# A change to a kernel

A Trainium2 kernel in raw Bass. Each change is traced through the code before it is run; then its result is given, and at the end why.

## The inputs

From the reference program:

~~~python
kernel_name = 'mk_metaformer_d1_conv_nhwc768_r4_23c597'
~~~

The reference program's inputs, by name, type and shape:

~~~text
x: float32 [2, 48, 48, 192]
L0_conv_registers: float32 [16, 192]
L0_conv_qkv_w: float32 [576, 192]
L0_conv_qkv_b: float32 [576]
L0_conv_out_w: float32 [192, 192]
L0_conv_out_b: float32 [192]
L0_ffn_gate_w: float32 [16, 192]
L0_ffn_w1: float32 [16, 512, 192]
L0_ffn_w2: float32 [16, 192, 512]
L0_ffn_w3: float32 [16, 512, 192]
L0_ffn_sw1: float32 [1024, 192]
L0_ffn_sw2: float32 [192, 1024]
L0_ffn_sw3: float32 [1024, 192]
~~~

## The kernel

This version passes the check below. Parts that the changes do not touch are left out, as marked.

~~~python
import itertools
import concourse.bass as bass
from concourse import mybir
from contextlib import ExitStack
def metaformer_block(nc, x, kv_reg_t, wqk, bqk, wv, bv, wo, bo, gate_t, w13a, w13b, w2, sw13, sw2,
                     ident, tri, mask_q, mask_k, token_ids, iota_e, iota_s, list_init, out):
    f32, bf16, i32 = mybir.dt.float32, mybir.dt.bfloat16, mybir.dt.int32
    ALU, ACT, AX = mybir.AluOpType, mybir.ActivationFunctionType, mybir.AxisListType
    ds = bass.ds
    D, SIDE, NB = 192, 48, 12
    BAND = 8 * SIDE
    T = NB * BAND
    NT = T // 128
    QR, QC, HALO = 8, 16, 3
    KR, KC = QR + 2 * HALO, QC + 2 * HALO
    NREG, H, E = 16, 12, 16
    NKEY = KR * KC
    CH = 110
    KW = 3 * CH
    PADT = HALO * SIDE
    KC0 = [min(max(QC * c - HALO, 0), SIDE - KC) for c in range(3)]
    HD = 16
    WR = QR * KC
    Q_PART, K_PART = (0, 0, 0, 1, 1, 2), (0, 1, 2, 0, 1, 0)
    EX, INTER = 16, 512
    SINTER = 1024
    SLOTS = 2 * T // 128 + EX
    V8, AHEAD = 8, 7
    USED = (2 * T - EX) // 128 + EX
    STEPS = -(-USED // V8)
    XW = 256
    ctx = ExitStack()
    with ctx:
        def sem(name):
            return ctx.enter_context(nc.semaphore(name))
        def sems(name, n):
            return [sem(f"{name}{i}") for i in range(n)]
        q_dram = nc.dram_tensor("q_dram", (3, 2, 96, NT, 128), bf16).ap()
        k_dram = nc.dram_tensor("k_dram", (3, 2, 96, 3, (T // SIDE + 2 * HALO) * KC), bf16).ap()
        kreg_dram = nc.dram_tensor("kreg_dram", (3, 2, 96, NREG), bf16).ap()
        v_dram = nc.dram_tensor("v_dram", (T + 2 * PADT, D), f32).ap()
        xn_dram = nc.dram_tensor("xn_dram", (T + 128, XW), f32).ap()
        xt_dram = nc.dram_tensor("xt_dram", (D, T), f32).ap()
        acc_dram = nc.dram_tensor("acc_dram", (T + 128, D), f32).ap()
        list_dram = nc.dram_tensor("list_dram", (128 * SLOTS, 2), i32).ap()
        top = nc.sbuf_usable_end // 64 * 64 - 128
        cursor = [(nc.sbuf_base + 63) // 64 * 64]
        def place(name, shape, dt, at=None):
            size = 2 if dt == bf16 else 4
            for n in shape[1:]:
                size *= n
            size = (size + 31) // 32 * 32
            where = cursor[0] if at is None else at[0]
            t = nc.alloc_sbuf_tensor_at(name, shape, dt, offset=where)
            if at is None:
                cursor[0] += size
            else:
                at[0] += size
            return t
        wqk_sb = place("wqk_sb", [96, 2, 4, 96], f32)
        bqk_sb = place("bqk_sb", [96, 4], f32)
# ... lines 62 to 78 left out
        at = [arena]
        ksp = place("ksp", [120, 3, H, KW], bf16, at)
        qsp = place("qsp", [120, 3, H, 128], bf16, at)
        a_qf = place("a_qf", [96, 2, 2, BAND], f32, at)
        a_kf = place("a_kf", [96, 2, 2, BAND], f32, at)
        a_qr = place("a_qr", [96, 2, 2, 3, 128], f32, at)
        a_kr = place("a_kr", [96, 2, 3, 2, WR], f32, at)
# ... lines 86 to 92 left out
        at = [arena]
        w13a_sb = place("w13a_sb", [128, EX, 2, INTER], f32, at)
        w13b_sb = place("w13b_sb", [128, EX, INTER], f32, at)
        s_h = place("s_h", [128, 8, BAND], f32, at)
        s_sg = place("s_sg", [128, 2, BAND], f32, at)
        stage = at[0]
        assert qk_end <= stage
        at = [stage]
# ... lines 101 to 104 left out
        sums = place("sums", [128, 3, H], f32, at)
# ... lines 106 to 120 left out
        a_xn = place("a_xn", [128, 2, 3, D], f32, at)
        a_xnT = place("a_xnT", [96, 2, 2, BAND], f32, at)
        a_v = place("a_v", [128, 2, 3, D], f32, at)
        a_st = place("a_st", [128, 3, 6], f32, at)
# ... lines 125 to 131 left out
        at = [stage]
        w2_sb = place("w2_sb", [128, EX, 4, D], f32, at)
        after_w2 = at[0]
        at = [stage]
# ... lines 136 to 150 left out
        slot_f = place("slot_f", [128, SLOTS], f32, at)
        assert at[0] <= after_w2
        at = [after_w2]
        c_x2 = place("c_x2", [128, 3, D], f32, at)
        at = [max(b_end, at[0])]
        sw13a_sb = place("sw13a_sb", [128, 2, SINTER], f32, at)
        sw13b_sb = place("sw13b_sb", [128, SINTER], f32, at)
        sw2_sb = place("sw2_sb", [128, 8, D], f32, at)
        c_x = place("c_x", [128, 2, 2, BAND], f32, at)
        assert at[0] <= top, at[0]
        at = [max(b_end, after_w2)]
        xg = place("xg", [128, V8, XW], f32, at)
        xa = place("xa", [128, 2, 128], f32, at)
        xb1 = place("xb1", [128, 2, 128], f32, at)
        xb3 = place("xb3", [128, 2, 128], f32, at)
        m_sg = place("m_sg", [128, 2, INTER], f32, at)
        m_h = place("m_h", [128, 2, INTER], f32, at)
        m_hT = place("m_hT", [128, 2, INTER], f32, at)
        ys = place("ys", [128, V8, D], f32, at)
        assert at[0] <= nc.sbuf_usable_end
        ps = ctx.enter_context(nc.psum_tensor("ps", [128, 8, 512], f32))
        s_const = sem("s_const")
        s_zero = sem("s_zero")
        s_pad = sem("s_pad")
        r_ps = sem("r_ps")
        r_k = sem("r_k")
        r_kst = sem("r_kst")
        s_bq = sem("s_bq")
        s_ksp = sem("s_ksp")
        r_v = sem("r_v")
        r_vin = sem("r_vin")
        s_kpad = sem("s_kpad")
        a_xld = sems("a_xld", 2)
        a_var = sem("a_var")
        a_pow = sem("a_pow")
        b_var = sem("b_var")
        b_pow = sem("b_pow")
        s_half = sem("s_half")
        s_oz = sem("s_oz")
        a_norm = sem("a_norm")
        a_xTps = sem("a_xTps")
        a_xnTev = sem("a_xnTev")
        a_qps = sems("a_qps", 2)
        a_qev = sems("a_qev", 2)
        a_kps = sems("a_kps", 2)
        a_kev = sems("a_kev", 2)
        a_q1, a_q2, a_q3, a_qres = (sem(f"a_{n}") for n in ("q1", "q2", "q3", "qres"))
        a_k1, a_k2, a_k3, a_kres = (sem(f"a_{n}") for n in ("k1", "k2", "k3", "kres"))
        a_st1 = sems("a_st1", 2)
        a_st23 = sems("a_st23", 2)
        a_vps = sems("a_vps", 2)
        a_vev = sems("a_vev", 2)
        a_vst = sems("a_vst", 2)
        dve_s = sem("dve_s")
        b_qld = sems("b_qld", 3)
        b_kld = sems("b_kld", 3)
        b_xld = sems("b_xld", 3)
        b_xb = sem("b_xb")
        b_vld = sems("b_vld", 3)
        b_S = sems("b_S", 2)
        b_O = sems("b_O", 2)
        b_nm = sem("b_nm")
        b_exp = sems("b_exp", 2)
        b_T = sems("b_T", 2)
        b_TevD = sem("b_TevD")
        b_TevA = sem("b_TevA")
        b_rsum = sem("b_rsum")
        b_R = sem("b_R")
        b_oraw = sem("b_oraw")
        b_oTev = sem("b_oTev")
        b_Pps = sem("b_Pps")
        b_x2 = sem("b_x2")
        b_xn2 = sem("b_xn2")
        b_xTevD = sem("b_xTevD")
        b_xTevA = sem("b_xTevA")
        b_lg = sem("b_lg")
        b_x2st = sems("b_x2st", 3)
        b_xn2st = sems("b_xn2st", 3)
        b_xTst = sems("b_xTst", 3)
        r_sub = sem("r_sub")
        r_exp = sem("r_exp")
        r_m = sem("r_m")
        r_tot = sem("r_tot")
        r_totc = sem("r_totc")
        r_rank = sem("r_rank")
        r_done = sem("r_done")
        l_init = sem("l_init")
        l_cp = sem("l_cp")
        l_sc = sems("l_sc", 2)
        l_back = sem("l_back")
        c_w = sem("c_w")
        c_xld = sems("c_xld", 2)
        c_x2ld = sem("c_x2ld")
        c_a = sem("c_a")
        c_b = sem("c_b")
        c_silu = sem("c_silu")
        c_h = sem("c_h")
        c_zps = sem("c_zps")
        c_z = sem("c_z")
        c_acc = sem("c_acc")
        d_w = sem("d_w")
        d_half = sem("d_half")
        d_g = sems("d_g", V8)
        d_xTps = sems("d_xTps", 2)
        d_xTev = sems("d_xTev", 2)
        d_a = sems("d_a", 2)
        d_b = sems("d_b", 2)
        d_silu = sems("d_silu", 2)
        d_h = sems("d_h", 2)
        d_hTps = sems("d_hTps", 2)
        d_hTev = sem("d_hTev")
        d_yps = sems("d_yps", 2)
        d_y = sem("d_y")
        d_sc = sem("d_sc")
        s_out = sem("s_out")
        passed_pool = sem("passed_pool")
        passed_dve = sem("passed_dve")
        pair_stage = place("pair_stage", [128, 2, 2, 2], i32, [top])
        idx_stage = place("idx_stage", [128, 2, 2], i32, [top + 64])
        def patch(dram, i, c, w):
            return dram[ds(i * BAND, BAND), :].rearrange("(r c) d -> r c d", c=SIDE)[
                :, QC * c:QC * (c + 1), 0:w]
        def head(p, hh):
            h = 2 * p + hh
            return h // 4, 32 * (h % 4)
        def back(i, c):
            return (i, c - 1) if c else (i - 1, 2)
        def back2(i, c):
            return (i, 0) if c == 2 else (i - 1, c + 1)
        def pair_back(i, c, p, k):
            if p >= k:
                return i, c, p - k
            return None if type(i) is int and i + c == 0 else (*back(i, c), p - k + 6)
        def tails(i, c):
            return min(3 * i + c, 2) if type(i) is int else 2
        def turns(eng, n, body, last=None, apart=1):
            for j in range(apart):
                body(j)
            with eng.Fori(apart, n - 1 if last else n) as j:
                body(j)
            if last:
                last(n - 1)
        def upto(n):
            return max(n + 1, 0) if type(n) is int else n + 1
        def one_back(u, j):
            return 1 - u, j + u - 1
        def windows(a):
            rows = a.rearrange("p g (r c) -> p (g r) c", c=SIDE)
            return [rows[:, :, KC0[c]:KC0[c] + KC] for c in range(3)]
        block = ctx.enter_context(nc.Block())
        @block.sync
        def _(sp):
            for dst, src in ((wqk_sb, wqk), (bqk_sb, bqk), (wv_sb, wv), (bv_sb, bv), (wo_sb, wo), (bo_sb, bo),
                             (gate_sb, gate_t), (ident_sb, ident), (tri_sb, tri.bitcast(bf16)),
                             (ids_sb, token_ids), (iotae_sb, iota_e), (iotas_sb, iota_s), (reg_t, kv_reg_t)):
                sp.dma_start(dst[:], src).then_inc(s_const, 16)
            sp.dma_start(list_dram.rearrange("(p s) w -> p (s w)", p=128), list_init).then_inc(l_init, 16)
            def load_band(n, u, j):
                sp.wait_ge(a_norm, upto(n - 2))
                sp.dma_start(a_x[:, u, :, :], x[ds(n * BAND, BAND), :].rearrange(
                    "(s p) d -> p s d", p=128)).then_inc(a_xld[u], 16)
            def store_parts(n, u, parts, stored):
                for s in parts:
                    sp.wait_ge((a_q1, a_q2, a_q3)[s], n + 1)
                    sp.dma_start(q_dram[s, :, :, ds(3 * n, 3), :].rearrange("g p c x -> p g (c x)"),
                                 a_qs[:, u, s, :, :, :].rearrange("p g c x -> p g (c x)")).then_inc(stored[u], 16)
                    sp.wait_ge((a_k1, a_k2, a_k3)[s], n + 1)
                    for g in range(2):
                        sp.dma_start(k_dram[s, g, :, :, ds(WR * n + HALO * KC, WR)],
                                     a_ks[:, u, s, :, g, :]).then_inc(stored[u], 16)
            sp.dma_start(qsp[96:120, :, :, :].rearrange("p c h x -> p (c h) x"),
                         mask_q.bitcast(bf16).unsqueeze(1).broadcast_to([24, 3 * H, 128])).then_inc(s_ksp, 16)
            load_band(0, 0, 0)
            load_band(1, 1, 0)
            sp.wait_ge(r_k, 1)
            sp.dma_start(kreg_dram.rearrange("s g p x -> p (s g) x"),
                         reg_ks[:, :, :, :].rearrange("p s g x -> p (s g) x")).then_inc(r_kst, 16)
            sp.wait_ge(r_kst, 16)
            for c in range(3):
                for b in range(6):
                    sp.dma_start(ksp[HD * b:HD * (b + 1), c, :, NKEY:NKEY + NREG],
                                 kreg_dram[K_PART[b]].rearrange("g (h d) x -> d (g h) x", d=HD)
                                 ).then_inc(s_ksp, 16)
            def store_1(n, u):
                store_parts(n, u, (0,), a_st1)
            def store_23(n, u):
                store_parts(n, u, (1, 2), a_st23)
            def bands(j):
                for u in range(2):
                    load_band(2 * j + u, u, j)
                    store_23(2 * j + u - 4, u)
                    store_1(2 * j + u - 2, u)
# ... lines 343 to 365 left out
            def tile_in(i, c):
# ... lines 367 to 375 left out
                sp.wait_ge(b_O[1], 3 * upto(3 * i + c - 3))
                keys = v_dram[ds(i * BAND, KR * SIDE), :].rearrange("(r c) d -> r c d", c=SIDE)
                for k in range(3):
                    rows = min(5, KR - 5 * k)
                    sp.dma_start(vst[0:rows * KC, c, k, :],
                                 keys[5 * k:5 * k + rows, KC0[c]:KC0[c] + KC, :]).then_inc(b_vld[c], 16)
            def tile_out(i, c):
                m = 3 * i + c
                sp.wait_ge(b_x2, m + 1)
                sp.dma_start(patch(acc_dram, i, c, D), x2[:, c, :]).then_inc(b_x2st[c], 16)
                sp.wait_ge(b_xn2, 2 * m + 2)
                sp.dma_start(patch(xn_dram, i, c, XW), xn2[:, c, :]).then_inc(b_xn2st[c], 16)
                sp.wait_ge(b_xTevD, m + 1)
                sp.wait_ge(b_xTevA, m + 1)
                sp.dma_start(xt_dram.rearrange("(k p) t -> p k t", k=2)[:, :, ds(m * 128, 128)],
                             xn2T[:, c, :, :]).then_inc(b_xTst[c], 16)
# ... lines 392 to 410 left out
            sp.wait_ge(b_S[0], 1)
            sp.dma_start(sw13a_sb[0:96, :, :], sw13[:, 0, :, :]).then_inc(c_w, 16)
            sp.dma_start(sw13a_sb[96:128, :, :], sw13[0:32, 1, :, :]).then_inc(c_w, 16)
            for k in range(2):
                sp.dma_start(sw13b_sb[64 * k:64 * (k + 1), :], sw13[32:96, 1, k, :]).then_inc(c_w, 16)
            sp.dma_start(sw2_sb[:], sw2).then_inc(c_w, 16)
            with sp.Fori(1, NB) as i:
# ... lines 418 to 427 left out
            def load_x(n):
                tokens = ds(n * BAND, BAND)
                sp.dma_start(c_x[:, n % 2, 0, :], xt_dram[0:128, tokens]).then_inc(c_xld[n % 2], 16)
                for k in range(2):
                    sp.dma_start(c_x[64 * k:64 * (k + 1), n % 2, 1, :],
                                 xt_dram[128:192, tokens]).then_inc(c_xld[n % 2], 16)
            NW = 2 * (NB - EX // 2)
# ... lines 435 to 459 left out
        def _(pool):
# ... lines 461 to 465 left out
            def load_q(i, c, blocks=range(6)):
                pool.wait_ge(b_S[1], 3 * upto(3 * i + c - 3))
                for b in blocks:
                    pool.dma_start(qsp[HD * b:HD * (b + 1), c, :, :],
                                   q_dram[Q_PART[b], :, :, ds(3 * i + c, 1), :].rearrange(
                                       "g (h d) n x -> d (g h) (n x)", d=HD)).then_inc(b_qld[c], 16)
            def store_v(j, tile=None, last=False):
                for u in range(2):
                    if not (last and u):
                        root_a(2 * j + u + 1)
                    if type(j) is not int or j or u:
                        second_q(*one_back(u, j))
                    pool.wait_ge(a_vev[0], 3 * j + 2 + u)
                    pool.wait_ge(a_vev[1], 3 * j + 1 + 2 * u)
                    pool.dma_start(v_dram[ds(PADT + (2 * j + u) * BAND, BAND), :].rearrange(
                        "(s p) d -> p s d", p=128), a_v[:, u, :, :]).then_inc(a_vst[u], 16)
                    if tile is not None:
                        if tile + u == 0:
                            pool.wait_ge(a_st1[0], 48)
                            pool.wait_ge(a_st23[0], 96)
                        load_q(0, tile, range(3 * u, 3 * u + 3))
            def second_q(u, j):
                pool.wait_ge(a_qres, 2 * j + u + 1)
                pool.wait_ge(a_st23[u], 96 * j)
                pool.sem_inc(passed_pool, 1)
                nc.gpsimd.tensor_copy(a_qs[:, u, 1, :, :, :].rearrange("p c g x -> p (c g x)"),
                                      a_qr[:, u, :, :, :].rearrange("p c g x -> p (c g x)")).then_inc(a_q2, 1)
            def root_a(n):
                pool.wait_ge(a_var, n + 1)
                nc.gpsimd.tensor_tensor(a_rs[:, :], a_ve[:, :], minus_half[:, :], ALU.pow).then_inc(a_pow, 1)
            root_a(0)
            turns(pool, NB // 2 - 1, store_v, lambda j: store_v(j, 0), apart=2)
            store_v(NB // 2 - 1, 1, True)
            second_q(1, NB // 2 - 1)
            pool.wait_ge(s_const, 16 * 13)
            def root(i, c):
                pool.wait_ge(b_var, 3 * i + c + 1)
                nc.gpsimd.tensor_tensor(b_rs[:, :], b_ve[:, :], minus_half[:, 0:1], ALU.pow).then_inc(b_pow, 1)
            def stage_tile(i, c):
                pool.wait_ge(b_xld[c], 16 * i + 16)
                pool.wait_ge(b_x2, upto(3 * i + c - 3))
                nc.gpsimd.tensor_tensor(xb[:, c, :], x_p[:, c, :], bo_sb[:, :], ALU.add).then_inc(b_xb, 1)
# ... lines 508 to 549 left out
            def gather(j):
                if j >= V8:
                    pool.wait_ge(d_xTps[j % 2], (j - V8) // 2 + 1)
                pool.sem_inc(passed_pool, 1)
                nc.gpsimd.indirect_dma_start(xg[:, j % V8, :], None, xn_dram, bass.IndirectOffsetOnAxis(
                    ap=lists[:, j, 0:1], axis=0)).then_inc(d_g[j % V8], 16)
            def add_rows(j):
                pool.wait_ge(d_y, j + 1)
                if j:
                    pool.wait_ge(d_sc, 16 * j)
                pool.sem_inc(passed_pool, 1)
                nc.gpsimd.indirect_dma_start(acc_dram, bass.IndirectOffsetOnAxis(
                    ap=lists[:, j, 0:1], axis=0), ys[:, j % V8, :], None,
                    compute_op=ALU.add).then_inc(d_sc, 16)
# ... lines 564 to 570 left out
        def _(act):
            act.wait_ge(s_const, 16 * 13)
            act.wait_ge(s_bq, 1)
            def xnT_out(u, j):
                act.wait_ge(a_xTps, 2 * j + u + 1)
                nc.scalar.copy(a_xnT[:, u, :, :], ps[0:96, 0:2, 0:BAND]).then_inc(a_xnTev, 1)
            def second_k(u, j):
                act.wait_ge(a_kres, 2 * j + u + 1)
                act.wait_ge(a_st23[u], 96 * j)
                nc.scalar.copy(a_ks[:, u, 1, :, :, :].rearrange("p c g x -> p (c g x)"),
                               a_kr[:, u, :, :, :].rearrange("p c g x -> p (c g x)")).then_inc(a_k2, 1)
            def qk_out(j, last=False):
                for u in range(2):
                    act.wait_ge(a_qres, upto(2 * j + u - 2))
                    act.wait_ge(a_kres, upto(2 * j + u - 2))
                    for g in range(2):
                        act.wait_ge(a_qps[g], 2 * j + u + 1)
                        nc.scalar.activation(a_qf[:, u, g, :], ps[0:96, 2 + g, 0:BAND], ACT.Identity,
                                             bias=bq_scaled[:, g:g + 1], scale=0.25).then_inc(a_qev[g], 1)
                        if g == 1:
                            if not (last and u):
                                xnT_out(1 - u, j + u)
                        act.wait_ge(a_kps[g], 2 * j + u + 1)
                        nc.scalar.activation(a_kf[:, u, g, :], ps[0:96, 4 + g, 0:BAND], ACT.Identity,
                                             bias=bqk_sb[:, 2 + g:3 + g]).then_inc(a_kev[g], 1)
                    if type(j) is not int or j or u:
                        second_k(*one_back(u, j))
                    act.wait_ge(a_st1[u], 48 * j)
# ... lines 599 to 609 left out
            xnT_out(0, 0)
            turns(act, NB // 2, qk_out, lambda j: qk_out(j, True), apart=2)
            second_k(1, NB // 2 - 1)
            def probsT_odd(i, c, p):
                n = 3 * i + c
                act.wait_ge(b_T[1], 6 * n + p + 1)
                if p == 1 and tails(i, c) > 1:
                    tail_xT(*back2(i, c))
                if type(n) is not int or n or p > 1:
                    act.wait_ge(b_O[p % 2], 3 * n + p // 2)
                nc.scalar.copy(probsT[0:CH, p % 2, 1, :], ps[0:CH, 5, 0:3 * 128]).then_inc(b_TevA, 1)
# ... lines 621 to 633 left out
            def tail_oraw(i, c):
                act.wait_ge(b_O[1], 3 * (3 * i + c) + 3)
                act.wait_ge(b_oTev, 3 * i + c)
                nc.scalar.copy(o_raw[:, :], ps[:, 6, 0:3 * 128]).then_inc(b_oraw, 1)
            def tail_xT(i, c):
                act.wait_ge(b_xTst[c], 16 * i)
                nc.scalar.copy(xn2T[:, c, 1, :], ps[0:96, 5, 384:512]).then_inc(b_xTevA, 1)
# ... lines 641 to 653 left out
            def silus(n):
                for q in range(8 * n, 8 * n + 8):
                    act.wait_ge(c_a, q + 1)
                    if q >= 2:
                        act.wait_ge(c_h, q - 1)
                    nc.scalar.activation(s_sg[:, q % 2, :], ps[:, 2 * (q % 3), 0:BAND], ACT.Silu).then_inc(c_silu, 1)
            def xT_split(v, g):
                q = V8 // 2 * g + v // 2
                act.wait_ge(d_xTps[v % 2], q + 1)
                act.wait_ge(d_b[v % 2], q)
                bank = 6 + v % 2
                nc.scalar.copy(xa[:, v % 2, :], ps[:, bank, 0:128]).then_inc(d_xTev[v % 2], 1)
                nc.scalar.copy(xb1[0:64, v % 2, :], ps[0:64, bank, 128:256]).then_inc(d_xTev[v % 2], 1)
                nc.scalar.copy(xb3[64:128, v % 2, :], ps[64:128, bank, 128:256]).then_inc(d_xTev[v % 2], 1)
            def d_step(g, n, last=False):
                for v in range(n):
                    q = V8 // 2 * g + v // 2
                    act.wait_ge(d_a[v % 2], q + 1)
                    act.wait_ge(d_h[v % 2], q)
                    nc.scalar.activation(m_sg[:, v % 2, :], ps[:, v % 2, :], ACT.Silu).then_inc(d_silu[v % 2], 1)
                    if not (last and v == n - 1):
                        xT_split((v + 1) % V8, g + (v + 1) // V8)
            for n in range(NB):
                silus(n)
            xT_split(0, 0)
            turns(act, STEPS, lambda g: d_step(g, V8), lambda g: d_step(g, USED - V8 * g, True))
        @block.vector
        def _(dve):
            start, steps = [0], [0]
            def count_from(n):
                start[0], steps[0] = n, 0
            def signal(ins):
                steps[0] += 1
                ins.then_inc(dve_s, 1)
            def signalled():
                dve.wait_ge(dve_s, start[0] + steps[0])
            def step(ins):
                signal(ins)
                signalled()
# ... lines 693 to 705 left out
            REG_STEPS = 4
            A_STEPS = 2
            def stats(n, u, j):
                count_from(REG_STEPS + A_STEPS * n)
                dve.wait_ge(a_xld[u], 16 * j + 16)
                for s in range(3):
                    ins = nc.vector.bn_stats(a_st[:, s, :], a_x[:, u, s, :])
                step(ins)
                dve.sem_inc(passed_dve, 1)
                for s in range(3):
                    ins = nc.vector.bn_aggr(a_mv[:, s, :], a_st[:, s, :])
                step(ins)
                nc.vector.tensor_scalar(a_ve[:, :], a_mv[:, :, 1], 1e-6, None, ALU.add).then_inc(a_var, 1)
            def normalize(n, u, j):
                dve.wait_ge(a_pow, n + 1)
                dve.wait_ge(a_xTps, upto(n - 2))
                for s in range(3):
                    ins = nc.vector.tensor_scalar(a_xn[:, u, s, :], a_x[:, u, s, :], a_mv[:, s, 0:1],
                                                  a_rs[:, s:s + 1], ALU.subtract, ALU.mult)
                ins.then_inc(a_norm, 1)
# ... lines 726 to 740 left out
            def third(u, j):
                for left, parts, second, made in ((a_qr, a_qs, a_q2, a_q3), (a_kr, a_ks, a_k2, a_k3)):
                    dve.wait_ge(second, 2 * j + u + 1)
                    nc.vector.tensor_tensor(*(a.rearrange("p c g x -> p (c g x)") for a in (
                        parts[:, u, 2, :, :, :], left[:, u, :, :, :], parts[:, u, 1, :, :, :])),
                        ALU.subtract).then_inc(made, 1)
            def v_out(j, last=False):
                for u in range(2):
                    n = 2 * j + u
                    before = type(j) is not int or j or u
                    def v_add(s):
                        w = 3 * u + s
                        dve.wait_ge(a_vps[w % 2], 3 * j + w // 2 + 1)
                        nc.vector.tensor_tensor(a_v[:, u, s, :], ps[:, 6 + w % 2, 0:D], bv_sb[:, :],
                                                ALU.add).then_inc(a_vev[w % 2], 1)
                    dve.wait_ge(a_vst[u], 16 * j)
                    v_add(0)
                    v_add(1)
                    if not (last and u):
                        stats(n + 1, 1 - u, j + u)
                        normalize(n + 1, 1 - u, j + u)
                    if type(j) is not int or j:
                        third(u, j - 1)
                    if before:
# ... lines 765 to 767 left out
            normalize(0, 0, 0)
            turns(dve, NB // 2, v_out, lambda j: v_out(j, True), apart=2)
            dve.wait_ge(a_vev[0], 3 * NB // 2)
            nc.vector.memset(ps[:, 6, :], 0.0).then_inc(s_oz, 1)
# ... lines 772 to 775 left out
            B_STEPS = 3
            def probsT_even(i, c, p):
                n = 3 * i + c
                dve.wait_ge(b_T[0], 6 * n + p + 1)
                if p == 1 and tails(i, c) > 1:
                    tail_xT(*back2(i, c))
                if p == 3 and tails(i, c) > 1:
                    tail_logits(n - 2)
                if type(n) is not int or n or p > 1:
                    dve.wait_ge(b_O[p % 2], 3 * n + p // 2)
                nc.vector.tensor_copy(probsT[0:CH, p % 2, 0, :], ps[0:CH, 4, 0:3 * 128]).then_inc(b_TevD, 1)
            def tail_sums(i, c):
                dve.wait_ge(b_exp[1], 3 * (3 * i + c) + 3)
                signal(nc.vector.reciprocal(rsum1[:, :], sums[:, c, :]))
            def tail_rsum(i, c):
                signalled()
                dve.wait_ge(b_R, 3 * i + c)
                nc.vector.tensor_copy(rsum[:, :, :], rsum1[:, :].unsqueeze(2).broadcast_to([128, H, 32])
                                      ).then_inc(b_rsum, 1)
            def tail_oT(i, c):
                dve.wait_ge(b_oraw, 3 * i + c + 1)
                dve.wait_ge(b_R, 3 * i + c + 1)
                dve.wait_ge(b_Pps, 3 * i + c)
                nc.vector.tensor_tensor(oT[:, :, :].rearrange("p a b -> p (a b)"), o_raw[:, :],
                                        ps[:, 7, 0:3 * 128], ALU.mult).then_inc(b_oTev, 1)
            def tail_x2(i, c):
                dve.wait_ge(b_Pps, 3 * i + c + 1)
                dve.wait_ge(b_xb, 3 * i + c + 1)
                dve.wait_ge(b_x2st[c], 16 * i)
                nc.vector.tensor_tensor(x2[:, c, :], ps[:, 7, 0:D], xb[:, c, :], ALU.add).then_inc(b_x2, 1)
            def tail_stats(i, c):
                dve.wait_ge(b_x2, 3 * i + c + 1)
                signal(nc.vector.bn_stats(b_st[:, :], x2[:, c, :]))
            def tail_mean():
                signalled()
                dve.sem_inc(passed_dve, 1)
                signal(nc.vector.bn_aggr(b_mv[:, :], b_st[:, :]))
            def tail_var():
                signalled()
                nc.vector.tensor_scalar(b_ve[:, :], b_mv[:, 1:2], 1e-5, None, ALU.add).then_inc(b_var, 1)
            def tail_norm(i, c):
                dve.wait_ge(b_pow, 3 * i + c + 1)
                dve.wait_ge(b_xn2st[c], 16 * i)
                for lo, hi, at0 in ((0, D, 0), (128, D, D)):
                    nc.vector.tensor_scalar(xn2[:, c, at0:at0 + hi - lo], x2[:, c, lo:hi], b_mv[:, 0:1],
                                            b_rs[:, 0:1], ALU.subtract, ALU.mult).then_inc(b_xn2, 1)
            def tail_xT(i, c):
                dve.wait_ge(b_xTst[c], 16 * i)
                nc.vector.tensor_copy(xn2T[:, c, 0, :], ps[0:96, 4, 384:512]).then_inc(b_xTevD, 1)
            def tail_logits(m):
                nc.vector.tensor_copy(logits[:, ds(m, 1), :].squeeze(1), ps[:, 4, 384:384 + E]).then_inc(b_lg, 1)
            def b_tile(i, c):
# ... lines 828 to 830 left out
                for p in range(6):
                    dve.wait_ge(b_S[p % 2], 3 * n + p // 2 + 1)
                    nc.vector.tensor_reduce(nmax[:, p % 2, :], ps[:, 2 * (p % 2):2 * (p % 2) + 2, 0:KW],
                                            AX.X, ALU.max, negate=True).then_inc(b_nm, 1)
                    if p == 5 and tails(i, c):
                        tail_x2(*back(i, c))
# ... lines 837 to 879 left out
            def wide(a):
                return a[:, :].unsqueeze(2).broadcast_to([128, NT, E])
            def narrow(a):
                return a.unsqueeze(1).broadcast_to([128, NT, E])
            def by_tile(a):
                return a[:].rearrange("p e n -> p n e")
            def flat(a):
                return a[:].rearrange("p e n -> p (e n)")
            half = E // 2 * NT
            v = nc.vector
            def scores_to_pairs():
# ... lines 891 to 910 left out
            def pairs_to_rows():
                dve.wait_ge(r_tot, 1)
                v.tensor_copy(flat(total).rearrange("p (a f) -> p a f", a=2), ps[:, 6:8, 0:half]
                              ).then_inc(r_totc, 1)
                dve.wait_ge(r_totc, 1)
# ... lines 916 to 926 left out
                yield v.tensor_tensor(flat(first_row).rearrange("p (a f) -> p a f", a=2),
                                      flat(first_row).rearrange("p (a f) -> p a f", a=2),
                                      ps[:, 6:8, 0:half], ALU.add)
                for k in range(2):
                    yield v.tensor_tensor(rt[5][:], rt[3 + k][:], by_tile(first_row), ALU.mult)
# ... lines 932 to 943 left out
            def take(route, n):
                for ins in itertools.islice(route, n):
                    step(ins)
            def band(n, route=(), pace=0):
                for m in range(8):
                    q = 8 * n + m
                    dve.wait_ge(c_silu, q + 1)
                    dve.wait_ge(c_b, q + 1)
                    v.tensor_tensor(s_h[:, m, :], s_sg[:, q % 2, :], ps[:, 2 * (q % 3) + 1, 0:BAND],
                                    ALU.mult).then_inc(c_h, 1)
                    take(route, pace)
                take(route, 99)
                for s in range(3):
                    w = 3 * n + s
                    dve.wait_ge(c_zps, w + 1)
                    dve.wait_ge(c_x2ld, 48 * n + 48)
                    v.tensor_tensor(c_x2[:, s, :], ps[:, 6 + w % 2, 0:D], c_x2[:, s, :], ALU.add).then_inc(c_z, 1)
# ... lines 961 to 974 left out
            def hT_out(v, g):
                q = V8 // 2 * g + v // 2
                dve.wait_ge(d_hTps[v % 2], q + 1)
                dve.wait_ge(d_yps[v % 2], q)
                nc.vector.tensor_copy(m_hT[:, v % 2, :], ps[:, 4, :]).then_inc(d_hTev, 1)
            def y_out(j, v, g):
                dve.wait_ge(d_yps[v % 2], V8 // 2 * g + v // 2 + 1)
                if type(j) is not int or j >= V8:
                    dve.wait_ge(d_sc, 16 * (j - V8 + 1))
                nc.vector.tensor_scalar(ys[:, v, :], ps[:, 5, 0:D], lists[:, ds(j, 1), 1].bitcast(f32), None,
                                        ALU.mult).then_inc(d_y, 1)
            def d_step(g, n, first=False):
                for v in range(n):
                    q = V8 // 2 * g + v // 2
                    pv, pg = ((v - 1), g) if v else (V8 - 1, g - 1)
                    if not (first and v == 0):
                        hT_out(pv, pg)
                    dve.wait_ge(d_silu[v % 2], q + 1)
                    dve.wait_ge(d_b[v % 2], q + 1)
                    dve.wait_ge(d_hTps[v % 2], q)
                    nc.vector.tensor_tensor(m_h[:, v % 2, :], m_sg[:, v % 2, :], ps[:, 2 + v % 2, :],
                                            ALU.mult).then_inc(d_h[v % 2], 1)
                    if not (first and v == 0):
                        y_out(V8 * g + v - 1, pv, pg)
            d_step(0, V8, True)
            d_step(1, V8)
            with dve.Fori(2, STEPS - 1) as g:
# ... lines 1002 to 1006 left out
        def _(pe):
            mm, tr = nc.tensor.matmul, nc.tensor.transpose
            pe.wait_ge(s_const, 16 * 13)
            for g in range(2):
                for c in range(2):
                    mm(ps[0:96, 2, NREG * g:NREG * (g + 1)], wqk_sb[:, c, 2 + g, :], reg_t[:, c, :],
                       start=c == 0, stop=c == 1)
            for c in range(2):
                ins = mm(ps[0:NREG, 3, 0:D], reg_t[:, c, :], wv_sb[:, c, :], start=c == 0, stop=c == 1)
            ins.then_inc(r_ps, 1)
            pe.wait_ge(r_k, 1)
            pe.wait_ge(r_v, 1)
            def transpose_x(n, u, j):
                pe.wait_ge(a_norm, n + 1)
                pe.wait_ge(a_xnTev, n)
                for c in range(2):
                    for s in range(3):
                        ins = tr(ps[0:96, c, 128 * s:128 * (s + 1)], a_xn[:, u, s, 96 * c:96 * (c + 1)],
                                 ident_sb[:, :])
                ins.then_inc(a_xTps, 1)
            def qkv(j, last=False):
                for u in range(2):
                    n = 2 * j + u
                    pe.wait_ge(a_xnTev, n + 1)
                    def v_mm(s):
                        w = 3 * u + s
                        pe.wait_ge(a_vev[w % 2], 3 * j + w // 2)
                        for c in range(2):
                            ins = mm(ps[:, 6 + w % 2, 0:D], a_xnT[:, u, c, 128 * s:128 * (s + 1)],
                                     wv_sb[:, c, :], start=c == 0, stop=c == 1)
                        ins.then_inc(a_vps[w % 2], 1)
                    v_mm(0)
                    v_mm(1)
                    for g in range(4):
                        if g == 3 and not (last and u):
                            transpose_x(n + 1, 1 - u, j + u)
                        made, used, bank = ((a_qps, a_qev, 2), (a_kps, a_kev, 4))[g % 2]
                        pe.wait_ge(used[g // 2], n)
                        for c in range(2):
                            ins = mm(ps[0:96, bank + g // 2, 0:BAND], wqk_sb[:, c, 2 * (g % 2) + g // 2, :],
                                     a_xnT[:, u, c, :], start=c == 0, stop=c == 1)
                        ins.then_inc(made[g // 2], 1)
                    v_mm(2)
            transpose_x(0, 0, 0)
            turns(pe, NB // 2, qkv, lambda j: qkv(j, True))
            for r in range(2):
                pe.wait_ge(a_qev[r], NB)
# ... lines 1054 to 1058 left out
            def scores(i, c, p):
                n = 3 * i + c
                if p == 0:
                    pe.wait_ge(b_qld[c], 96 * i + 96)
                    pe.wait_ge(b_kld[c], 112 * i + 112)
                pe.wait_ge(b_exp[p % 2], 3 * n + p // 2)
                for hh in range(2):
                    ins = mm(ps[:, 2 * (p % 2) + hh, 0:KW], qsp[0:120, c, 2 * p + hh, :],
                             ksp[0:120, c, 2 * p + hh, :], start=True, stop=True)
                ins.then_inc(b_S[p % 2], 1)
            def token_T(i, c, half):
                if half == 0:
                    pe.wait_ge(b_xn2, 2 * (3 * i + c) + 2)
                return tr(ps[0:96, 4 + half, 384:512], xn2[:, c, 96 * half:96 * (half + 1)], ident_sb[:, :])
            def gate(i, c):
                m = 3 * i + c
                pe.wait_ge(b_xTevD, m + 1)
                pe.wait_ge(b_xTevA, m + 1)
                for k in range(2):
                    ins = mm(ps[:, 4, 384:384 + E], xn2T[:, c, k, :], gate_sb[:, k, :], start=k == 0, stop=k == 1)
                return ins
            def probs_T(i, c, p):
                n = 3 * i + c
                last = type(i) is int and (i, c, p) == (NB - 1, 2, 5)
                pe.wait_ge(b_exp[p % 2], 3 * n + p // 2 + 1)
                for hh in range(2):
                    pe.wait_ge((b_TevD, b_TevA)[hh], 6 * n + p)
                    if p == 1 and tails(i, c) > 1:
                        token_T(*back2(i, c), hh)
                    if last:
                        token_T(i, 1, hh)
                    if p == 3 and tails(i, c) > 1 and hh == 0:
                        gate(*back2(i, c))
                    for k in range(3):
                        ins = tr(ps[0:CH, 4 + hh, 128 * k:128 * (k + 1)], probs[:, p % 2, hh, CH * k:CH * (k + 1)],
                                 ident_sb[:, :])
                    ins.then_inc(b_T[hh], 1)
            def values(i, c, p):
                n = 3 * i + c
                if p == 0:
                    pe.wait_ge(b_vld[c], 48 * i + 48)
                    pe.wait_ge(b_oraw, n)
                pe.wait_ge(b_TevD, 6 * n + p + 1)
                pe.wait_ge(b_TevA, 6 * n + p + 1)
                for k in range(3):
                    for hh in range(2):
                        h = 2 * p + hh
                        g, r = head(p, hh)
                        ins = mm(ps[r:r + 16, 6, 128 * g:128 * (g + 1)], vst[0:CH, c, k, 16 * h:16 * h + 16],
                                 probsT[0:CH, p % 2, hh, 128 * k:128 * (k + 1)], start=k == 0, stop=k == 2)
                ins.then_inc(b_O[p % 2], 1)
            def tail_R(i, c):
                m = 3 * i + c
                pe.wait_ge(b_rsum, m + 1)
                pe.wait_ge(b_x2, m)
                for g in range(3):
                    ins = tr(ps[:, 7, 128 * g:128 * (g + 1)],
                             rsum[:, 4 * g:4 * g + 4, :].rearrange("p h x -> p (h x)"), ident_sb[:, :])
                ins.then_inc(b_R, 1)
            def tail_proj(i, c):
                m = 3 * i + c
                pe.wait_ge(b_oTev, m + 1)
                tail_proj_g(0)
                tail_proj_g(1)
            def tail_proj_g(g):
                ins = mm(ps[:, 7, 0:D], oT[:, g, :], wo_sb[:, g, :], start=g == 0, stop=g == 2)
                if g == 2:
                    ins.then_inc(b_Pps, 1)
            def b_tile(i, c):
                for p in range(6):
                    scores(i, c, p)
                    if tails(i, c):
                        if p == 3:
                            tail_R(*back(i, c))
                        if p == 4:
                            tail_proj(*back(i, c))
                        if p == 5:
                            tail_proj_g(2)
                    if pair_back(i, c, p, 2):
                        probs_T(*pair_back(i, c, p, 2))
                    if pair_back(i, c, p, 3):
                        values(*pair_back(i, c, p, 3))
            for n in range(3):
                b_tile(0, n)
            with pe.Fori(1, NB) as i:
                for c in range(3):
                    b_tile(i, c)
            probs_T(NB - 1, 2, 4)
            values(NB - 1, 2, 3)
            probs_T(NB - 1, 2, 5)
            values(NB - 1, 2, 4)
            values(NB - 1, 2, 5)
            tail_R(NB - 1, 2)
            gate(NB - 1, 1).then_inc(b_T[0], 1)
            tail_proj(NB - 1, 2)
            tail_proj_g(2)
            for half in range(2):
                token_T(NB - 1, 2, half).then_inc(b_T[half], 1)
            gate(NB - 1, 2).then_inc(b_T[0], 1)
            def count_pairs(k, made):
                for a in range(2):
                    ins = mm(ps[:, 6 + a, 0:E // 2 * NT], tri_sb[:, k, :],
                             rt_m[:, E // 2 * a:E // 2 * (a + 1), :].rearrange("p e n -> p (e n)"),
                             start=True, stop=True)
                ins.then_inc(made, 1)
            def chunk_rows(n, m):
                q = 8 * n + m
                for k, used in enumerate((c_silu, c_h)):
                    if q >= 3:
                        pe.wait_ge(used, q - 2)
                    mm(ps[:, 2 * (q % 3) + k, 0:BAND], sw13a_sb[:, k, 128 * m:128 * (m + 1)],
                       c_x[:, n % 2, 0, :], start=True, stop=False)
            def chunk_tails(n, m):
                q = 8 * n + m
                for k, made in enumerate((c_a, c_b)):
                    half = slice(64 * k, 64 * (k + 1))
                    mm(ps[:, 2 * (q % 3) + k, 0:BAND], sw13b_sb[half, 128 * m:128 * (m + 1)],
                       c_x[half, n % 2, 1, :], start=False, stop=True).then_inc(made, 1)
            def band(n):
                pe.wait_ge(c_xld[n % 2], 48 * (n // 2) + 48)
                for m in range(0, 8, 2):
                    if n == 1 and m == 2:
                        pe.wait_ge(r_totc, 1)
                        count_pairs(0, r_rank)
                    chunk_rows(n, m)
                    chunk_rows(n, m + 1)
                    chunk_tails(n, m)
                    chunk_tails(n, m + 1)
                for s in range(3):
                    w = 3 * n + s
                    if w >= 2:
                        pe.wait_ge(c_z, w - 1)
                    if n == 1 and s == 0:
                        pe.wait_ge(c_h, 8 * n + 4)
                    for m in range(8):
                        if s == 0:
                            pe.wait_ge(c_h, 8 * n + m + 1)
                        ins = mm(ps[:, 6 + w % 2, 0:D], s_h[:, m, 128 * s:128 * (s + 1)], sw2_sb[:, m, :],
                                 start=m == 0, stop=m == 7)
                    ins.then_inc(c_zps, 1)
            pe.wait_ge(b_lg, NT)
            pe.wait_ge(c_w, 80)
            band(0)
            pe.wait_ge(r_m, 1)
            pe.wait_ge(c_z, 3)
            count_pairs(1, r_tot)
            for n in range(1, NB):
                band(n)
            pe.wait_ge(d_w, 48 * EX // 2)
            pe.wait_ge(r_done, 1)
            pe.wait_ge(d_half, 2)
            pe.wait_ge(c_z, 3 * NB)
            def x_T(v, g):
                q = V8 // 2 * g + v // 2
                pe.wait_ge(d_g[v], 16 * g + 16)
                pe.wait_ge(d_xTev[v % 2], 3 * q)
                for k in range(2):
                    ins = tr(ps[:, 6 + v % 2, 128 * k:128 * (k + 1)], xg[:, v, 128 * k:128 * (k + 1)], ident_sb[:, :])
                ins.then_inc(d_xTps[v % 2], 1)
            def h_T(v, g):
                q = V8 // 2 * g + v // 2
                pe.wait_ge(d_h[v % 2], q + 1)
                pe.wait_ge(d_hTev, V8 * g + v)
                for k in range(4):
                    ins = tr(ps[:, 4, 128 * k:128 * (k + 1)], m_h[:, v % 2, 128 * k:128 * (k + 1)], ident_sb[:, :])
                ins.then_inc(d_hTps[v % 2], 1)
            def y_mm(j, v, g):
                e = pe.value_load(slot_expert[0:1, ds(j, 1)], min_val=0, max_val=EX - 1)
                pe.wait_ge(d_hTev, j + 1)
                pe.wait_ge(d_y, j)
                for k in range(4):
                    ins = mm(ps[:, 5, 0:D], m_hT[:, v % 2, 128 * k:128 * (k + 1)],
                             w2_sb[:].rearrange("p e k d -> p (e k d)")[:, ds(e * (4 * D) + k * D, D)],
                             start=k == 0, stop=k == 3)
                ins.then_inc(d_yps[v % 2], 1)
            def d_step(g, n, first=False, last=False):
                for v in range(n):
                    j = V8 * g + v
                    q = V8 // 2 * g + v // 2
                    pv, pg = ((v - 1), g) if v else (V8 - 1, g - 1)
                    e = pe.value_load(slot_expert[0:1, ds(j, 1)], min_val=0, max_val=EX - 1)
                    wa = w13a_sb[:].rearrange("p e k d -> p (e k d)")
                    wb = w13b_sb[:].rearrange("p e d -> p (e d)")
                    pe.wait_ge(d_xTev[v % 2], 3 * q + 3)
                    for k, (half, used, made) in enumerate(((xb1, d_silu, d_a), (xb3, d_h, d_b))):
                        pe.wait_ge(used[v % 2], q)
                        mm(ps[:, 2 * k + v % 2, :], xa[:, v % 2, :], wa[:, ds(e * (2 * INTER) + k * INTER, INTER)],
                           start=True, stop=False)
                        mm(ps[:, 2 * k + v % 2, :], half[:, v % 2, :], wb[:, ds(e * INTER, INTER)],
                           start=False, stop=True).then_inc(made[v % 2], 1)
                        if k == 0:
                            if not (last and v == n - 1):
                                x_T((v + 1) % V8, g + (v + 1) // V8)
                            if not (first and v == 0):
                                h_T(pv, pg)
                    if not (first and v == 0):
                        y_mm(j - 1, pv, pg)
            x_T(0, 0)
            d_step(0, V8, True)
            with pe.Fori(1, STEPS - 1) as g:
                d_step(g, V8)
            d_step(STEPS - 1, USED - V8 * (STEPS - 1), last=True)
            h_T((USED - 1) % V8, STEPS - 1)
            y_mm(USED - 1, (USED - 1) % V8, STEPS - 1)
def _lay_out(x, L0_conv_registers, L0_conv_qkv_w, L0_conv_qkv_b, L0_conv_out_w, L0_conv_out_b,
             L0_ffn_gate_w, L0_ffn_w1, L0_ffn_w2, L0_ffn_w3, L0_ffn_sw1, L0_ffn_sw2, L0_ffn_sw3):
    import numpy as np
    def arr(a):
        return np.asarray(a)
    def halves(w):
        return np.ascontiguousarray(w.reshape(2, 96, -1).transpose(1, 0, 2))
    D, H = 192, 12
    qkv_w, qkv_b = arr(L0_conv_qkv_w), arr(L0_conv_qkv_b)
    wo = np.zeros((4, 32, 3, D), np.float32)
    wo[:, :16] = arr(L0_conv_out_w).T.reshape(3, 4, 16, D).transpose(1, 2, 0, 3)
    wo = wo.reshape(128, 3, D)
    o = {
        "x": arr(x).reshape(-1, D),
        "kv_reg_t": halves(arr(L0_conv_registers).T),
        "wqk": halves(qkv_w[:2 * D].T).reshape(96, 2, 4, 96),
        "bqk": np.ascontiguousarray(qkv_b[:2 * D].reshape(4, 96).T),
        "wv": halves(qkv_w[2 * D:].T),
        "bv": np.broadcast_to(qkv_b[2 * D:], (128, D)).copy(),
# ... lines 1282 to 1291 left out
    def bf(a):
        return (np.ascontiguousarray(a, np.float32).view(np.uint32) >> 16).astype(np.uint16)
    o["ident"] = np.eye(128, dtype=np.float32)
    t = np.arange(128)
# ... lines 1296 to 1301 left out
    for i in range(12):
        for c in range(3):
# ... lines 1304 to 1306 left out
            for r in range(8):
                lo = min(max(8 * (i % 6) + r - 3, 0), 41)
                mk[r, i, c, :308] = np.where((kr >= lo) & (kr < lo + 7), 0, -1e30)
            for q in range(16):
                lo = min(max(16 * c + q - 3, 0), 41)
                mk[8 + q, i, c, :308] = np.where((kc >= lo) & (kc < lo + 7), 0, -1e30)
    mk[:8, :, :, 324:] = -1e30
    o["mask_k"] = bf(mk.reshape(24, -1))
# ... lines 1315 to 1321 left out
    o["list_init"] = li.reshape(128, -1)
    return o
def kernel(**inputs):
    import concourse.bacc as _bacc
    from concourse import mybir as _mybir
    from concourse.bass_utils import run_bass_kernel_spmd as _run
    nc = _bacc.Bacc("TRN2", target_bir_lowering=False, num_devices=1)
    arrays, args = {}, []
    for name, a in _lay_out(**inputs).items():
        arrays[f"in_{name}"] = a
        args.append(nc.dram_tensor(f"in_{name}", a.shape, _mybir.dt.from_np(a.dtype), kind="ExternalInput").ap())
    out = nc.dram_tensor("out", (4608, 192), _mybir.dt.float32, kind="ExternalOutput").ap()
    metaformer_block(nc, *args, out)
    r = _run(nc, [arrays], core_ids=[0])
    return r.results[0]["out"].reshape(2, 48, 48, 192)
~~~

## The check

Each version is built for the chip and then run in the instruction-level simulator with its race detector on. The run must end, and the outputs must be finite and agree with the reference within bounds. A version can fail by a data race, a semaphore race, a deadlock, NaN or inf, wrong values, a read of memory that it has not written, or a refusal by the build. The simulator fills memory that was never written with NaN and refuses most reads of bytes that still belong to an earlier tile.

## Change 1, to the kernel above

~~~diff
--- before.py
+++ after.py
@@ -1161,29 +1161,33 @@
                              rt_m[:, E // 2 * a:E // 2 * (a + 1), :].rearrange("p e n -> p (e n)"),
                              start=True, stop=True)
                 ins.then_inc(made, 1)
-            def chunk_rows(n, m):
+            def chunk(n, m):
                 q = 8 * n + m
-                for k, used in enumerate((c_silu, c_h)):
-                    if q >= 3:
-                        pe.wait_ge(used, q - 2)
-                    mm(ps[:, 2 * (q % 3) + k, 0:BAND], sw13a_sb[:, k, 128 * m:128 * (m + 1)],
-                       c_x[:, n % 2, 0, :], start=True, stop=False)
-            def chunk_tails(n, m):
-                q = 8 * n + m
-                for k, made in enumerate((c_a, c_b)):
-                    half = slice(64 * k, 64 * (k + 1))
-                    mm(ps[:, 2 * (q % 3) + k, 0:BAND], sw13b_sb[half, 128 * m:128 * (m + 1)],
-                       c_x[half, n % 2, 1, :], start=False, stop=True).then_inc(made, 1)
+                bank = 2 * (q % 3)
+                cols = slice(128 * m, 128 * (m + 1))
+                lo, hi = slice(0, 64), slice(64, 128)
+                def part(k, half, first=False, last=False):
+                    return mm(ps[:, bank + k, 0:BAND], sw13a_sb[half, k, cols], c_x[half, n % 2, 0, :],
+                              start=first, stop=last)
+                def tail(k, half):
+                    return mm(ps[:, bank + k, 0:BAND], sw13b_sb[half, cols], c_x[half, n % 2, 1, :],
+                              start=False, stop=False)
+                if q >= 3:
+                    pe.wait_ge(c_silu, q - 2)
+                    pe.wait_ge(c_h, q - 2)
+                part(0, lo, first=True)
+                part(1, hi, first=True)
+                tail(0, lo)
+                tail(1, hi)
+                part(1, lo, last=True).then_inc(c_b, 1)
+                part(0, hi, last=True).then_inc(c_a, 1)
             def band(n):
                 pe.wait_ge(c_xld[n % 2], 48 * (n // 2) + 48)
-                for m in range(0, 8, 2):
+                for m in range(8):
                     if n == 1 and m == 2:
                         pe.wait_ge(r_totc, 1)
                         count_pairs(0, r_rank)
-                    chunk_rows(n, m)
-                    chunk_rows(n, m + 1)
-                    chunk_tails(n, m)
-                    chunk_tails(n, m + 1)
+                    chunk(n, m)
                 for s in range(3):
                     w = 3 * n + s
                     if w >= 2:
~~~

### Trace

1. Diff inventory.
- `chunk_rows(n, m)` and `chunk_tails(n, m)` become one `chunk(n, m)`. It touches PSUM banks `2*(q%3)` and `2*(q%3)+1`, columns 0:384, and reads `sw13a_sb`, `sw13b_sb`, `c_x`.
- The 128-row matmul of each k is cut into a low half (partitions 0:64) and a high half (64:128). The 64-row tails stay low for k=0 and high for k=1.
- The waits on `c_silu` and `c_h` now both stand ahead of the first matmul. `c_b` is now raised before `c_a`.
- `band` walks `range(8)` one chunk at a time instead of two interleaved.

2. Operands. `sw13a_sb[half, k, cols]` is 64 x 128 at partition 0 or 64, and `c_x[half, n % 2, 0, :]` is 64 x 384 at the same start partition. The output is 128 x 384 fp32, or 1536 bytes of a 2048-byte bank. Start partitions 0 and 64 are legal row-tile positions. The old code already used the same halves for `sw13b_sb`, so neither shape nor dtype gives the build a new reason to refuse.

3. Are all bytes written before the read? `sw13a_sb` rows 0:96 and 96:128 come from two loads, `sw13b_sb` from two, and `sw2_sb` from one. That is five loads of 16, closed by `pe.wait_ge(c_w, 80)`. `c_x[:, n % 2, 0, :]` gets one load and plane 1 gets two, so 48 per band. `pe.wait_ge(c_xld[n % 2], 48 * (n // 2) + 48)` covers all three. Splitting a read into halves adds no new byte.

4. Is the arithmetic the same? Bank k=0 receives part(0,lo), tail(0,lo), part(0,hi): features 0:64, then 128:192 with the k=0 tail weights, then 64:128. Bank k=1 receives part(1,hi), tail(1,hi), part(1,lo). Each sums 192 features once. Only fp32 addition order differs, so the intended numbers agree.

5. Accumulation flags. In bank k=0 the first issued is `part(0, lo, first=True)`, and in bank k=1 it is `part(1, hi, first=True)`. All three matmuls of a bank write 128 output partitions and the same 384 columns. The start clears that bank only, and the two groups are in different banks. `last=True` falls on the third matmul of each group. No group clears another's bits.

6. Reuse of banks, by numbers.
- q=0,1,2 use banks 0/1, 2/3, 4/5 and no wait.
- q=3 returns to banks 0/1 with `c_silu >= 1` and `c_h >= 1`. The silu of q=0 has read bank 0, and the multiply of q=0 has read bank 1.
- q=50 uses banks 4/5 and waits for 48, which covers q=47.
- q=95 uses banks 4/5 and waits for 93, which covers q=92.
The vector and scalar engines are therefore out of a bank before PE writes it again.

7. Could the reordered increments release a reader early? `act.wait_ge(c_a, q + 1)` is met by part(0,hi), the last of bank k=0. `dve.wait_ge(c_b, q + 1)` is met by part(1,lo), the last of bank k=1. The Trainium skill's tensor-engine page says matmuls complete in program order, so each increment also follows the earlier two of its bank. Each semaphore still rises by one per chunk from one engine, and waits are against running totals. No semaphore race shows.

8. Can the waits lock? Chunk q needs the silu and multiply of q-3. Those need `c_a` and `c_b` of q-3, already issued. `c_silu` comes from the scalar engine, which waits `c_h >= q-1`, also earlier work. At n=1, m=2 the call `count_pairs(0, r_rank)` still follows chunks 8 and 9 and precedes chunk 10, as before. Parts of the DVE route are left out, but its position relative to the PE chunks is unchanged. No cycle appears.

9. Which row tiles and banks are neighbours now? For q=0:
- part(0,lo): rows 0-63, bank 0
- part(1,hi): rows 64-127, bank 1
- tail(0,lo): rows 0-63, bank 0
- tail(1,hi): rows 64-127, bank 1
- part(1,lo): rows 0-63, bank 1
- part(0,hi): rows 64-127, bank 0
The first four keep the low tile on bank 0 and the high tile on bank 1, so a concurrent pair is always in different banks.

10. What orders the fifth matmul after the fourth? tail(1,hi) and part(1,lo) are adjacent in the queue, sit in different row tiles and write the same bank 1, same quadrants, same columns. part(1,lo) must follow tail(0,lo), which holds its rows, but tail(0,lo) and tail(1,hi) are a concurrent pair. Once the low rows are free, tail(1,hi) is still streaming or draining its last columns. The tensor-engine page gives about 4 ns between starts of matmuls in distinct row groups, so in-order start and end do not make the two disjoint in time. No `pe.wait_ge` lies between them; the only waits are at the head of the chunk.

11. Does any rule permit that overlap? The Trainium skill's PSUM page says different row tiles may not access one bank at the same time, that software must synchronise them, and that such pairs into one bank and quadrant raise a collision or give wrong sums. The suspicion of step 10 therefore stands as an unordered conflict. It recurs in all 96 chunks.

12. Did the old code have the same pair? `chunk_rows` used all 128 rows, so it overlaps every row tile and cannot run beside a half. `chunk_tails(n, m)` sent the low tile to bank 2*(q%3) and the high tile to the next one, and the following chunk's tails used two other banks. No two half tiles ever shared a bank there. The hazard is new.

13. The sixth matmul, part(0,hi), shares bank 0 with tail(0,lo). part(1,lo) stands between them on the low rows, and part(0,hi) follows tail(1,hi) on the high rows. That pair is further apart, though still only queue order separates it. Between chunks, part(0,lo) of q+1 opens another bank pair, so no clash arises there.

14. Weighing. Operands, sums, flags, reader semaphores and waits all hold. The first fault is tail(1,hi) against part(1,lo): two row tiles accumulating into one PSUM bank with nothing between them. It is met at q=0, ahead of any numerical comparison. The forecast is a race report for a PSUM bank conflict; the remaining doubt is whether the detector treats two accumulations of one PE queue as ordered.

Verdict before the run: it fails with a data race (chance of passing: 30 in 100).

### Result

The version failed with a data race.

~~~text
PsumBankConflict: PSUM bank conflict (core 0): PE WRITE(ps) and the earlier PE WRITE(ps) both use PSUM bank 1, partitions 0-31, and nothing orders them: the earlier instruction is PE instruction #3634 and engine PE is only synchronized with PE instructions through #3630. PSUM collision: two Tensor Engine matmuls from different row tiles (stationary operands at SBUF partitions 64 and 0, tiling mode 64x128) write the same PSUM bank quadrant (partitions 0-127 and 0-127) without ordering. The PE array runs different row tiles of one tiling mode concurrently; on trn2 this is NRT error 1004 (PSUM_COLLISION) at 4 or more fp32 columns per matmul and silently wrong sums at 1-2 columns.
Prior Instruction I-6626 :  PE Matmult out=[dt.float32@ps_set+512:[[4096, 128], [1, 384]]] in=[dt.float32@c_x_144_set+98688:[[1536, 64], [1, 384]], dt.float32@sw13b_sb_142_set+65536:[[1024, 64], [1, 128]]] start_tensor_calc=False stop_tensor_calc=False tile_size=(64, 128) tile_position=(64, 0) 
Current Instruction I-6627 :  PE Matmult out=[dt.float32@ps_set+512:[[4096, 128], [1, 384]]] in=[dt.float32@c_x_144_set:[[1536, 64], [1, 384]], dt.float32@sw13a_sb_141_set+1024:[[2048, 64], [1, 128]]] start_tensor_calc=False stop_tensor_calc=True tile_size=(64, 128) tile_position=(0, 0)  update:S[c_b]++1
~~~

## Trying a fix

Step 10 found it: I-6626, PE #3634, is `tail(1, hi)` and I-6627 is `part(1, lo, last=True)`, both in bank 1, with PE synchronized only through #3630. One completion wait between them also orders `part(0, hi, last=True)` after `tail(0, lo)`, step 13's pair, keeping the half tiles.

~~~diff
--- before.py
+++ after.py
@@ -243,4 +243,5 @@
         c_x2ld = sem("c_x2ld")
         c_a = sem("c_a")
+        c_cross = sem("c_cross")
         c_b = sem("c_b")
         c_silu = sem("c_silu")
@@ -1179,5 +1180,6 @@
                 part(1, hi, first=True)
                 tail(0, lo)
-                tail(1, hi)
+                tail(1, hi).then_inc(c_cross, 1)
+                pe.wait_ge(c_cross, q + 1)
                 part(1, lo, last=True).then_inc(c_b, 1)
                 part(0, hi, last=True).then_inc(c_a, 1)
~~~

The increment fires when `tail(1, hi)` completes, and matmuls complete in order, so all four earlier matmuls end before the tiles exchange banks. The count is q + 1, one per chunk, raised before its wait, so no lock follows. One semaphore is added. A left-out reload of `c_x` that waits only for `c_b` could still overtake `part(0, hi)`, since `c_a` now comes last; a wait on `c_h` would be safe. Chance of passing: 85 in 100.

The patched version passed the check.

The run confirms that one completion wait orders both bank crossings in all 96 chunks, though it was not run on a chip. The patch cures the fault and keeps every half tile. The overlap it takes away of `tail(1, hi)` with `part(1, lo, last=True)` is the fault itself. The forecast's reload of `c_x` that waits only for `c_b` was a guess at left-out lines; the passing run reported no such race.

## Why change 1 failed

The deciding rule is on the Trainium skill's PSUM page and in the message: different row tiles may not access one bank at once, and software must order them. Before the change no bank took both half tiles. A run on a chip would be at risk too: the page reports error 1004 for such writes at 4 or more fp32 columns, and here there are 384.

The trace in hindsight. Steps 9 to 11 decided it. The result settles the doubt left in step 14: two accumulations on one PE queue count as unordered across row tiles of one tiling mode. Step 5's and step 7's claims about flags and increments are not contradicted by the message. Step 13 left the bank 0 pair, `tail(0, lo)` and `part(0, hi, last=True)`, with only queue order between its writes. The run of the failing version stopped before that pair; in the patched version the wait on `c_cross` orders it too, because matmuls complete in program order. Step 8 rested partly on the left-out DVE route.

To carry over. When matmuls are split into row tiles, list for each PSUM bank the row tile of every matmul in issue order. Where two different row tiles of one tiling mode write one bank and quadrant, look for a wait between them on the completion of the earlier one, or of a matmul issued after it, or for an explicit drain.
